# A change to a kernel

A Trainium2 kernel in Tile for eight cores. Each change is traced through the code before it is run; then its result is given, and at the end why.

## The inputs

From the reference program:

~~~python
kernel_name = 'mk_xattn_seq_d2_seqx_r8_f164f6'
~~~

The reference program's inputs, by name, type and shape, before any split over the cores:

~~~text
x: bfloat16 [8, 256, 160]
ctx_768: bfloat16 [8, 512, 96]
L0_xattn_n1_g: bfloat16 [160]
L0_xattn_n1_b: bfloat16 [160]
L0_xattn_q1: bfloat16 [160, 160]
L0_xattn_k1: bfloat16 [160, 160]
L0_xattn_v1: bfloat16 [160, 160]
L0_xattn_o1_w: bfloat16 [160, 160]
L0_xattn_o1_b: bfloat16 [160]
L0_xattn_n2_g: bfloat16 [160]
L0_xattn_n2_b: bfloat16 [160]
L0_xattn_q2: bfloat16 [160, 160]
L0_xattn_k2: bfloat16 [96, 160]
L0_xattn_v2: bfloat16 [96, 160]
L0_xattn_o2_w: bfloat16 [160, 160]
L0_xattn_o2_b: bfloat16 [160]
L0_xattn_n3_g: bfloat16 [160]
L0_xattn_n3_b: bfloat16 [160]
L0_xattn_ff_w1: bfloat16 [160, 1280]
L0_xattn_ff_b1: bfloat16 [1280]
L0_xattn_ff_w2: bfloat16 [640, 160]
L0_xattn_ff_b2: bfloat16 [160]
L1_xattn_Wq: bfloat16 [160, 160]
L1_xattn_Wk: bfloat16 [96, 160]
L1_xattn_Wv: bfloat16 [96, 160]
L1_xattn_Wq_ca: bfloat16 [4, 160]
L1_xattn_Wk_ca: bfloat16 [96, 160]
L1_xattn_Wv_ca: bfloat16 [96, 160]
L1_xattn_Wout: bfloat16 [160, 160]
L1_xattn_b_out: bfloat16 [160]
~~~

## The kernel

This version passes the check below. Parts that the changes do not touch are left out, as marked.

~~~python
from concourse import mybir
import concourse.bass as bass
BF = mybir.dt.bfloat16
F32 = mybir.dt.float32
I32 = mybir.dt.int32
ACTF = mybir.ActivationFunctionType
ALU = mybir.AluOpType
AX = mybir.AxisListType
ET = mybir.EngineType
def input_shard_spec():
    b = ("core_a", "core_b", "hbm")
    return {"x": (b, None, None), "ctx_768": (b, None, None)}
def kernel(tc, ins, outs):
    nc = tc.nc
    out = outs[0]
    L0 = lambda n: ins["L0_xattn_" + n]
    L1 = lambda n: ins["L1_xattn_" + n]
    S8 = 8.0 ** -0.5
    S20 = 20.0 ** -0.5
    G = nc.gpsimd
    V = nc.vector
    A = nc.scalar
    with (
        tc.tile_pool(name="sb", bufs=1) as sb,
        tc.tile_pool(name="pp", bufs=4) as pp,
        tc.psum_pool(name="ps", bufs=1) as psp,
    ):
        def T(name, shape, dt=BF):
            return sb.tile(shape, dt, name=name)
        cnt = [0, 0]
        def PB(bank, shape, dt=F32):
            cnt[0] += 1
            return psp.tile(shape, dt, name="b%d_%d" % (bank, cnt[0]), offset=2048 * bank)
        def MS(shape, dt=F32):
            return PB(7, shape, dt)
        def AV(shape=(128, 512), dt=F32):
            return PB(6, list(shape), dt)
        def SC():
            cnt[1] ^= 1
            return PB(3 - 3 * cnt[1], [128, 3, 512])
        def mm(o, l, r, start=True, stop=True, **kw):
            nc.tensor.matmul(o, l, r, start=start, stop=stop, **kw)
        with tc.manual_schedule(engines={ET.PE, ET.DVE, ET.Activation, ET.Pool}):
            def wload(name, src, bias=None):
                t = T(name, [81 if bias is not None else 80, 2, src.shape[1]])
                SP.dma_start(out=t[0:80], in_=src.rearrange("(k p) n -> p k n", p=80))
                if bias is not None:
                    SP.dma_start(out=t[80:81, 1, :], in_=bias.rearrange("(o n) -> o n", o=1))
                return t
            def gbload(n):
                t = T(n + "gb_b", [80, 2, 2])
                with nc.allow_non_contiguous_dma(reason="tiny"):
                    SP.dma_start(out=t[:, 0, :], in_=L0(n + "_g").rearrange("(k p) -> p k", p=80))
                    SP.dma_start(out=t[:, 1, :], in_=L0(n + "_b").rearrange("(k p) -> p k", p=80))
                return t, T(n + "gb", [80, 2, 2], F32)
            def load(name, src):
                t = T(name, list(src.shape))
                SP.dma_start(out=t[:], in_=src[:, :])
                return t
            SP = nc.sync
# ... lines 61 to 107 left out
            def ln_stats(xin, n):
                st = T("st" + n, [128, 6], F32)
                mv = T("mv" + n, [128, 2], F32)
                rs = T("rs" + n, [128, 1], F32)
                V.bn_stats(st[:], xin)
                V.bn_aggr(mv[:], st[:])
                V.tensor_scalar(rs[:], mv[:, 1:2], 1e-5, None, ALU.add)
                G.tensor_tensor(rs[:], rs[:], nhalf[:], ALU.pow)
                return mv, rs
            def ln_norm(xin, n, mv, rs):
                xn = T("xn" + n, [128, 160])
                V.tensor_scalar(xn[:], xin, mv[:, 0:1], rs[:, 0:1], ALU.subtract, ALU.mult)
                return xn
            def transp80(src, pt, ident_n=128):
                for k in range(2):
                    nc.tensor.transpose(pt[:, k, :], src[:, 80 * k:80 * k + 80], ident[:ident_n, :ident_n])
            def ln_hT(xn, gb, hT, cols, banks):
                if len(banks) == 1:
                    pt = PB(banks[0], [80, 2, 128], BF)
# ... lines 127 to 137 left out
            def rep(w, name):
                r = T(name, [80, 2, 4, 32])
                G.tensor_copy(r[:], w[0:80, :, None, 128:160].to_broadcast([80, 2, 4, 32]))
                reps[id(w)] = r
            def wblk(w, k, blk):
                if blk == 0:
                    return w[0:80, k, 0:128]
                return reps[id(w)][:, k].rearrange("p a b -> p (a b)")
            def projT(ps, w, blk, hT, cols):
                for k in range(2):
                    mm(ps, wblk(w, k, blk), hT[0:80, k, cols], start=(k == 0), stop=(k == 1))
            def qmask(ps, dst):
                V.tensor_tensor(dst, ps[:, None, :].to_broadcast([128, 4, 128]),
                                mask[:, :, None].to_broadcast([128, 4, 128]), ALU.mult)
# ... lines 152 to 185 left out
            qmask(pq1[:], qm1[0][:, 1])
            cnt[1] = 1
            def front():
                ps = MS([128, 256])
                projT(ps[:], k1, 1, h1T, slice(0, 256))
                V.tensor_copy(kT1[:, 1, :], ps[:])
                ps = AV([128, 320])
                for jt in range(2):
                    for k in range(2):
                        mm(ps[:, 160 * jt:160 * jt + 160], h1T[:, k, 128 * jt:128 * jt + 128], v1[0:80, k, :], start=(k == 0), stop=(k == 1))
                V.tensor_copy(va1[:, :, :, 0:8], ps[:].rearrange("p (t h d) -> p t h d", t=2, d=8))
            def rest1():
                for blk in range(2):
                    ps = MS([128, 128])
                    projT(ps[:], q1, blk, h1T, h1)
                    qmask(ps[:], qm1[1][:, blk])
                    yield 1
                ps = MS([128, 512])
                mm(ps[:], k2r[:].rearrange("p a b -> p (a b)"), ctxT[:])
                V.tensor_copy(kT2[:, 1, :], ps[:])
                yield 1
                for c in range(2):
                    ps = MS([128, 320])
                    for t in range(2):
                        mm(ps[:, 160 * t:160 * t + 160], ctxT[:, 128 * (2 * c + t):128 * (2 * c + t) + 128], v2[:])
                    V.tensor_copy(va2[:, 2 * c:2 * c + 2, :, 0:8], ps[:].rearrange("p (t h d) -> p t h d", t=2, d=8))
                    if c == 0:
                        yield 1
            class Att:
                def __init__(self, units, smat, avmat, scale, fin):
                    self.units, self.smat, self.avmat, self.scale, self.fin = units, smat, avmat, scale, fin
                    self.av, self.first = None, True
            tasks = []
            def spawn(gen, at=None):
                try:
                    t = [gen, next(gen), at is not None]
                    tasks.insert(len(tasks) if at is None else at, t)
                    return t
                except StopIteration:
                    pass
            def step(t):
                try:
                    t[1] = next(t[0])
                except StopIteration:
                    tasks.remove(t)
            def pull():
                free, ran = True, False
                for i, t in enumerate(list(tasks)):
                    if t[1] > 0:
                        t[1] -= 1
                        if i == 0 and t[1] < 2:
                            free = False
                    elif free and not ran:
                        step(t)
                        ran = True
            def lazy(gen):
                yield 0
                yield from gen
            def finish(t):
                while t in tasks:
                    step(t)
            def finish_all():
                while tasks:
                    step(tasks[0])
            def groups_of(a):
                gs = [a.units[i:i + 3] for i in range(0, len(a.units), 3)]
                return [Group(a, us, i == len(gs) - 1) for i, us in enumerate(gs)]
            class Group:
                def __init__(self, a, us, last):
                    self.a, self.us, self.last = a, us, last
                def scores(self):
                    self.sc = SC()
                    for s, u in enumerate(self.us):
                        self.a.smat(u, self.sc[:, s, :])
                def consume(self):
                    self.p = pp.tile([128, 3, 512], BF, name="p")
                    m = len(self.us)
                    A.activation(self.p[:, 0:m, :], self.sc[:, 0:m, :], ACTF.Exp, scale=self.a.scale)
                def post(self):
                    a = self.a
                    if a.av is None:
                        a.av = AV([128, 512], F32)
                    for s, u in enumerate(self.us):
                        a.avmat(u, self.p[:, s, :], a)
                    if self.last:
                        spawn(a.fin(a.av), sum(t[2] for t in tasks))
            def stream(items, pre=None, hooks={}):
                n = len(items)
                for it in items[0:2]:
                    it.scores()
                if pre:
                    pre()
                for g, it in enumerate(items):
                    it.consume()
                    last = getattr(it, "last", False)
                    if last:
                        it.post()
                    if g + 2 < n:
                        items[g + 2].scores()
                    if not last and not (g + 1 < n and getattr(items[g + 1], "last", False)):
                        pull()
                    if not last:
                        it.post()
                    if g < n - 1 and not (getattr(items[g + 1], "last", False)):
                        pull()
                    if g in hooks:
                        hooks[g]()
            def attn8(qm, kT, va, njt, fin):
                units = []
                for kk in range(njt):
                    units += [(rg, kk, rg, 0) for rg in range(4)]
                units += [(4, jt, jt % 4, 1) for jt in range(njt)]
                def smat(u, o):
                    g, jt, rg, blk = u
                    r = slice(32 * rg, 32 * rg + 32)
                    mm(o, kT[r, blk, 128 * jt:128 * jt + 128], qm[r, blk, :, :].rearrange("p a b -> p (a b)"))
                def avmat(u, p, a):
                    g, jt, rg, blk = u
                    for lh in range(4):
                        h = 4 * g + lh
                        mm(a.av[:, 9 * h:9 * h + 9], p[:, 128 * lh:128 * lh + 128], va[:, jt, h, :],
                           start=a.first, stop=True, skip_group_check=True)
                        a.first = False
                return Att(units, smat, avmat, S8, fin)
            def norm(av, H, d, n, P=128):
                a3 = av[:P, 0:H * (d + 1)].rearrange("p (h e) -> p h e", e=d + 1)
                rl = T("rl" + n, [P, H], F32)
                V.reciprocal(rl[:], a3[:, :, d])
                o = T("on" + n, [P, H, d])
                V.tensor_tensor(o[:], a3[:, :, 0:d], rl[:, :, None].to_broadcast([P, H, d]), ALU.mult)
                return o[:].rearrange("p h e -> p (h e)")
# ... lines 317 to 319 left out
            def gap20(w, name, rows):
                g = T(name, [rows, 8, 32])
                G.memset(g[:], 0.0)
                G.tensor_copy(g[:, :, 0:20], w[:].rearrange("p (h d) -> p h d", d=20))
                return g[:].rearrange("p h e -> p (h e)")
# ... lines 325 to 331 left out
            E = T("E", [96, 2, 128])
# ... lines 333 to 346 left out
            G.memset(xg[:], 0.0)
            G.memset(xg[:, :, :, 20:21], 1.0)
            qcn = T("qcn", [96, 8, 32])
            qcT = T("qcT", [128, 2, 96])
            wqT = T("wqT", [80, 2, 160])
            kb = T("kb", [80, 2, 8, 4])
            vb = T("vb", [80, 2, 8, 4])
            Mt = T("Mt", [80, 2, 32])
            Nt = T("Nt", [32, 160])
            wqcag = gap20(wqca, "wqcag", 4)
            caT = ctxT[:].rearrange("p (t j) -> p t j", j=128)[:, :, 127]
            oTs = {}
            for n in ("10", "11", "20", "21", "30", "31"):
                oTs[n] = T("oT" + n, [81, 2, 128])
                G.memset(oTs[n][64:81, 1, :], 1.0)
            def otrans(o, n):
                pt = MS([80, 2, 128], BF)
                transp80(o, pt)
                V.tensor_copy(oTs[n][0:80], pt[:])
                return oTs[n]
            def oproj(oT, w, res, xo):
                ps = MS([128, 160])
                mm(ps[:], oT[0:80, 0, :], w[0:80, 0, :], True, False)
                mm(ps[:], oT[0:81, 1, :], w[0:81, 1, :], False, True)
                V.tensor_tensor(xo, ps[:], res, ALU.add)
            def chain(av, n, w, res, xo, gb, gbb, hT, banks, lazily=False):
                if lazily:
                    yield 0
                o = norm(av, 20, 8, n)
                yield 1
                oT = otrans(o, n)
                yield 0
                oproj(oT, w, res, xo)
                mv, rs = ln_stats(xo, n + "n")
                if gbb is not None:
                    V.tensor_copy(gb[:], gbb[:])
                yield 3
                xn = ln_norm(xo, n + "n", mv, rs)
                ln_hT(xn, gb, hT, slice(0, 128), banks)
                yield 0
            x1 = [T("x1%d" % h, [128, 160], F32) for h in range(2)]
            x2 = [T("x2%d" % h, [128, 160], F32) for h in range(2)]
            x3 = [T("x3%d" % h, [128, 160], F32) for h in range(2)]
            h2T = [T("h2T%d" % h, [80, 2, 128]) for h in range(2)]
            qm2 = [T("qm2%d" % h, [128, 2, 4, 128]) for h in range(2)]
# ... lines 392 to 395 left out
            def chain1(hf):
                def f(av):
                    yield from chain(av, "1%d" % hf, o1, x[:, hf, :], x1[hf][:], gb2, gb2b if hf == 0 else None, h2T[hf], ((7, 2), (7,))[hf], hf == 1)
                    for blk in range(2):
                        ps = MS([128, 128])
                        projT(ps[:], q2, blk, h2T[hf], slice(0, 128))
                        qmask(ps[:], qm2[hf][:, blk])
                        if blk == 0:
                            chain1_ready.append(hf)
                            yield 1
                return f
            def chain2(hf):
                def f(av):
                    yield from chain(av, "2%d" % hf, o2, x1[hf][:], x2[hf][:], gb3, gb3b if hf == 0 else None, h3T[hf], ((7,), (7, 5))[hf])
                return f
            spawn_rest = lambda: (front(), spawn(lazy(rest1())))
            stream([g for hf in range(2) for g in groups_of(attn8(qm1[hf], kT1, va1, 2, chain1(hf)))], pre=spawn_rest)
            cA, cB = [t for t in tasks if t[2]]
            for t in [t for t in tasks if not t[2]]:
                finish(t)
            pks = [PB(b, [128, 512]) for b in (0, 1)]
            pvs = [PB(b, [128, 320]) for b in (3, 4)]
            pw = PB(5, [128, 320])
            for blk in range(2):
                mm(pks[blk][:], wkg[:, 128 * blk:128 * blk + 128], ctxT[:])
            for t in range(4):
                mm(pvs[t // 2][:, 160 * (t % 2):160 * (t % 2) + 160], ctxT[:, 128 * t:128 * t + 128], wv[:])
            for blk in range(2):
                A.copy(kT3[:, blk, :], pks[blk][:])
            A.copy(va3[:, 0:2, :, 0:20], pvs[0][:].rearrange("p (t h d) -> p t h d", t=2, d=20))
            step(cA)
            A.copy(va3[:, 2:4, :, 0:20], pvs[1][:].rearrange("p (t h d) -> p t h d", t=2, d=20))
            for blk in range(2):
                mm(pw[:, 160 * blk:160 * blk + 160], sel[:].rearrange("p a b -> p (a b)"), wq[:, blk, :])
            A.copy(wqg[:, :, :, 0:20], pw[:].rearrange("p (b h d) -> p b h d", b=2, d=20))
            step(cA)
            step(cB)
            cnt[1] = 0
            def prepare():
                ps = MS([96, 256])
                mm(ps[:], ca[:], wqcag)
                V.tensor_scalar(qcn[:].rearrange("p h e -> p (h e)"), ps[:], S20, None, ALU.mult)
                yield 1
                pt = MS([80, 2, 160], BF)
                for a in range(2):
                    for b in range(2):
                        nc.tensor.transpose(pt[:, a, 80 * b:80 * b + 80], wq[:, b, 80 * a:80 * a + 80], ident[:80, :80])
                V.tensor_copy(wqT[:], pt[:])
                yield 1
                pt = MS([128, 2, 96], BF)
                for blk in range(2):
                    nc.tensor.transpose(pt[:, blk, :], qcn[:, 4 * blk:4 * blk + 4, :].rearrange("p h e -> p (h e)"), ident[:96, :96])
                V.tensor_copy(qcT[:], pt[:])
                yield 1
                ps = MS([80, 2, 2, 4])
                for i, w in enumerate((wkca, wvca)):
                    for k in range(2):
                        mm(ps[:, i, k, :], w[:, 80 * k:80 * k + 80], caT)
                for i, dst in enumerate((kb, vb)):
                    V.tensor_tensor(dst[:], ps[:, i, :, None, :].to_broadcast([80, 2, 8, 4]),
                                    hmask[:, :, :, None].to_broadcast([80, 2, 8, 4]), ALU.mult)
                yield 1
                ps = MS([80, 512])
                for b in range(2):
                    for a in range(2):
                        mm(ps[:, 32 * b:32 * b + 32], wqT[:, a, 80 * b:80 * b + 80], kb[:, a, :, :].rearrange("p h t -> p (h t)"), start=(a == 0), stop=(a == 1))
                for a in range(2):
                    mm(ps[0:32, 64:224], vb[:, a, :, :].rearrange("p h t -> p (h t)"), wo[0:80, a, :], start=(a == 0), stop=(a == 1))
                V.tensor_scalar(Mt[:].rearrange("p a n -> p (a n)"), ps[:, 0:64], S20, None, ALU.mult)
                V.tensor_copy(Nt[:], ps[0:32, 64:224])
            class FF1:
                def __init__(self, hf, bank):
                    self.hf, self.g, self.a = hf, PB(bank, [128, 2, 512]), PB(bank + 2, [128, 512])
                    self.ge, self.ff = T("ge%d" % hf, [128, 640]), T("ff%d" % hf, [128, 640])
                def mms(self, lo, hi):
                    gf = self.g[:].rearrange("p a b -> p (a b)")
                    for i in range(lo, hi):
                        f = (5, 6, 7, 8, 9, 4, 0, 1, 2, 3)[i]
                        d = gf[:, 128 * i:128 * i + 128] if i < 6 else self.a[:, 128 * (i - 6):128 * (i - 6) + 128]
                        h = h3T[self.hf]
                        mm(d, w1[0:80, 0, 128 * f:128 * f + 128], h[0:80, 0, :], True, False)
                        mm(d, w1[0:81, 1, 128 * f:128 * f + 128], h[0:81, 1, :], False, True)
                def gelu(self):
                    A.activation(self.ge[:], self.g[:].rearrange("p a b -> p (a b)")[:, 0:640], ACTF.Gelu)
                def mult(self):
                    V.tensor_tensor(self.ff[:, 0:512], self.a[:], self.ge[:, 0:512], ALU.mult)
                    V.tensor_tensor(self.ff[:, 512:640], self.g[:, 1, 128:256], self.ge[:, 512:640], ALU.mult)
            xgT = T("xgT", [128, 2, 256])
            qT3 = T("qT3", [128, 2, 256])
            mnx = [T("mnx%d" % h, [96, 2, 4], F32) for h in range(2)]
            def ff2(hf, ff):
                ps = AV([128, 160], F32)
                mm(ps[:], h3T[hf][0:81, 1, :], b2z[:], True, False)
                for f in range(5):
                    mm(ps[:], ff[:, 128 * f:128 * f + 128], w2[:, f, :], start=False, stop=(f == 4))
                V.tensor_tensor(xg[:, hf, :, 0:20], ps[:].rearrange("p (h d) -> p h d", d=20),
                                x2[hf][:].rearrange("p (h d) -> p h d", d=20), ALU.add)
                return ps
            def xfinal(hf, ps):
                V.tensor_tensor(x3[hf][:], ps[:], x2[hf][:], ALU.add)
            def xtrans(hf, bank=7):
                cols = slice(128 * hf, 128 * hf + 128)
                pt = PB(bank, [128, 2, 128], BF)
                for blk in range(2):
                    nc.tensor.transpose(pt[:, blk, :], xg[:, hf, 4 * blk:4 * blk + 4, :].rearrange("p h e -> p (h e)"), ident[:])
                (A.copy if hf == 0 else V.tensor_copy)(xgT[:, :, cols], pt[:])
            def qproj3(hf):
                cols = slice(128 * hf, 128 * hf + 128)
                ps = MS([128, 2, 128])
                for cb in range(2):
                    for rb in range(2):
                        mm(ps[:, cb, :], wqg[:, rb, 4 * cb:4 * cb + 4, :].rearrange("p h e -> p (h e)"), xgT[:, rb, cols],
                           start=(rb == 0), stop=(rb == 1))
                V.tensor_copy(qT3[:, :, cols], ps[:])
            class CaMax:
                def __init__(self, hf, banks, before=None, after=None):
                    self.hf, self.banks, self.before, self.after = hf, banks, before, after
                def scores(self):
                    if self.before:
                        self.before()
                    cols = slice(128 * self.hf, 128 * self.hf + 128)
                    sc = PB(self.banks[0], [128, 3, 512])
                    ps = PB(self.banks[1], [96, 256])
                    for blk in range(2):
                        for lh in range(4):
                            r = slice(32 * lh, 32 * lh + 32)
                            d = sc[0:96, lh, 128 * blk:128 * blk + 128] if lh < 3 else ps[:, 128 * blk:128 * blk + 128]
                            mm(d, qcT[r, blk, :], xgT[r, blk, cols])
                    m = mnx[self.hf]
                    V.tensor_reduce(m[:, :, 0:3].rearrange("p b l -> p l b"), sc[0:96, :, 0:256].rearrange("p l (b j) -> p l b j", b=2),
                                    AX.X, ALU.max, negate=True)
                    V.tensor_reduce(m[:, :, 3], ps[:].rearrange("p (b j) -> p b j", b=2), AX.X, ALU.max, negate=True)
                    if self.after:
                        self.after()
                def consume(self):
                    cnt[1] ^= 1
                def post(self):
                    pass
            fA = []
            def early_ff():
                fA.append(FF1(0, 3 - 3 * (1 - cnt[1])))
                fA[0].mms(0, 2)
            spawn(lazy(prepare()))
            stream([g for hf in range(2) for g in groups_of(attn8(qm2[hf], kT2, va2, 4, chain2(hf)))], hooks={12: early_ff})
            for t in [t for t in tasks if not t[2]]:
                finish(t)
            cB = tasks[0]
            fA = fA[0]
            lo = 3 - 3 * (1 - cnt[1])
            fA.mms(2, 6)
            fA.gelu()
            step(cB)
            fA.mms(6, 10)
            step(cB)
            fA.mult()
            step(cB)
            ps = ff2(0, fA.ff)
            xfinal(0, ps)
            finish(cB)
            xtrans(0, lo)
            fB = FF1(1, 3 - lo)
            fB.mms(0, 3)
            CaMax(0, (lo, 6)).scores()
            qproj3(0)
            fB.mms(3, 6)
            fB.gelu()
            fB.mms(6, 10)
            fB.mult()
            ps = ff2(1, fB.ff)
            cnt[1] = (0 if lo == 0 else 1)
            p2T = T("p2T", [32, 256])
            qcm = T("qcm", [128, 2, 96])
            def ca_query():
                V.tensor_tensor(qcn[:, :, 20:21], mnx[0][:].rearrange("p b l -> p (b l)")[:, :, None],
                                mnx[1][:].rearrange("p b l -> p (b l)")[:, :, None], ALU.min)
                pt = MS([128, 2, 96], BF)
                for blk in range(2):
                    nc.tensor.transpose(pt[:, blk, :], qcn[:, 4 * blk:4 * blk + 4, :].rearrange("p h e -> p (h e)"), ident[:96, :96])
                V.tensor_copy(qcm[:], pt[:])
            ca_av = []
            class CaGroup:
                def __init__(self, hs, first):
                    self.hs, self.first = hs, first
                def scores(self):
                    self.sc = SC()
                    for blk in range(2):
                        for jt in range(2):
                            for s, lh in enumerate(self.hs):
                                r = slice(32 * lh, 32 * lh + 32)
                                c = 96 * (2 * blk + jt)
                                mm(self.sc[:, s, c:c + 96], xgT[r, blk, 128 * jt:128 * jt + 128], qcm[r, blk, :])
                def consume(self):
                    m = len(self.hs)
                    self.p = pp.tile([128, 3, 512], BF, name="p")
                    A.activation(self.p[:, 0:m, 0:384], self.sc[:, 0:m, 0:384], ACTF.Exp)
                def post(self):
                    first = self.first
                    if first:
                        ca_av.append(MS([96, 512]))
                    av = ca_av[0]
                    for s, lh in enumerate(self.hs):
                        for blk in range(2):
                            h = 4 * blk + lh
                            for jt in range(2):
                                c = 96 * (2 * blk + jt)
                                mm(av[0:96, 21 * h:21 * h + 21], self.p[:, s, c:c + 96], xg[:, jt, h, 0:21],
                                   start=first, stop=True, skip_group_check=True)
                                first = False
                    if not self.first:
                        ca_av.append(spawn(ca_tail(), 0))
            def ca_tail():
                c1 = norm(ca_av[0], 8, 20, "ca", 96)
                yield 0
                pt = MS([80, 2, 96], BF)
                transp80(c1, pt, 96)
                c1T = T("c1T", [80, 2, 96])
                V.tensor_copy(c1T[:], pt[:])
                yield 0
                p2s = MS([96, 8, 4])
                for k in range(2):
                    mm(p2s[:].rearrange("p h t -> p (h t)"), c1T[:, k, :], Mt[:, k, :], start=(k == 0), stop=(k == 1))
                mx = T("mx", [96, 8], F32)
                V.tensor_reduce(mx[:], p2s[:], AX.X, ALU.max)
                sd = T("sd", [96, 8, 4], F32)
                V.tensor_tensor(sd[:], p2s[:], mx[:, :, None].to_broadcast([96, 8, 4]), ALU.subtract)
                pe = T("pe", [96, 8, 4], F32)
                A.activation(pe[:], sd[:], ACTF.Exp)
                sm = T("sm", [96, 8], F32)
                V.tensor_reduce(sm[:], pe[:], AX.X, ALU.add)
                rsm = T("rsm", [96, 8], F32)
                V.reciprocal(rsm[:], sm[:])
                p2 = T("p2", [96, 8, 4])
                V.tensor_tensor(p2[:], pe[:], rsm[:, :, None].to_broadcast([96, 8, 4]), ALU.mult)
                yield 1
                pq = MS([32, 256])
                mm(pq[:], p2[:].rearrange("p h t -> p (h t)"), E[:].rearrange("p h j -> p (h j)"))
                V.tensor_copy(p2T[:], pq[:])
            mine = T("mine", [128, 2, 160])
            def attn20(hf, fin):
                cols = slice(128 * hf, 128 * hf + 128)
                def smat(h, o):
                    r = slice(32 * (h % 4), 32 * (h % 4) + 32)
                    for jt in range(4):
                        mm(o[:, 128 * jt:128 * jt + 128], kT3[r, h // 4, 128 * jt:128 * jt + 128], qT3[r, h // 4, cols])
                def avmat(h, p, a):
                    for jt in range(4):
                        mm(a.av[:, 21 * h:21 * h + 21], p[0:127, 128 * jt:128 * jt + 128], va3[0:127, jt, h, :],
                           start=a.first, stop=True, skip_group_check=True)
                        a.first = False
                return Att(list(range(8)), smat, avmat, S20, fin)
            def fin3(hf):
                def f(av):
                    o = norm(av, 8, 20, "3%d" % hf)
                    yield 0
                    oT = otrans(o, "3%d" % hf)
                    if hf == 0:
                        yield 0
                        oproj(oT, wo, x3[0][:], x3[0][:])
                return f
            gA, gB = [groups_of(attn20(hf, fin3(hf))) for hf in range(2)]
            smax = CaMax(1, (3 - lo, 7), lambda: (xtrans(1), xfinal(1, ps)), lambda: qproj3(1))
            c0, c1 = CaGroup((0, 1, 2), True), CaGroup((3,), False)
            c0s = c0.scores
            c0.scores = lambda: (ca_query(), c0s())
            stream([gA[0], smax, gA[1], gA[2], c0, c1] + gB)
            while tasks:
                for t in list(tasks):
                    step(t)
            pa, po = PB(0, [128, 160]), PB(1, [128, 160])
            oT = oTs["31"]
            mm(po[:], oT[0:80, 0, :], wo[0:80, 0, :], True, False)
            mm(po[:], oT[0:81, 1, :], wo[0:81, 1, :], False, False)
            mm(pa[:], p2T[:, 0:128], Nt[:])
            mm(po[:], p2T[:, 128:256], Nt[:], False, True)
            V.tensor_tensor(mine[:, 0, :], pa[:], x3[0][:], ALU.add)
            V.tensor_tensor(mine[:, 1, :], po[:], x3[1][:], ALU.add)
        every = T("every", [128, 8, 320])
        with tc.collective(replica_groups=[list(range(8))], shared_outs=[every[:]], sems=1) as cc:
            (recv,) = cc.sems
            inc = cc.remote_dma_broadcast_einops(every[:], mine[:].rearrange("p h d -> p (h d)"), remote_sem=recv,
                                                 repeat="R p f -> S p R f")
            cc.wait_inc(recv, inc, acquire=[every[:]])
        nc.sync.dma_start(out=out[:, :, :].rearrange("r (p h) d -> p r (h d)", h=2), in_=every[:])
~~~

## The check

Each version is built for the chip and then run in the instruction-level simulator with its race detector on. The run must end, and the outputs must be finite and agree with the reference within bounds. A version can fail by a data race, a semaphore race, a deadlock, NaN or inf, wrong values, a read of memory that it has not written, or a refusal by the build. The simulator fills memory that was never written with NaN and refuses most reads of bytes that still belong to an earlier tile. Tile gives a tile its slot at its first write; tiles of one tag take their slots in the order in which the code first writes them, while other ready work may be reordered; a deadlock over slots is found when the kernel is built. The race detector takes semaphore waits and drains, with what follows from them, as order. Queue order serves between TensorE's matmuls and transposes, except in the row-tile case below; on another engine it does not order a compute instruction's write after an earlier compute instruction's read, whatever the distance. It also counts as data races, when nothing orders them, two engines on one PSUM bank and 32-partition quadrant, reads included; two matmuls from different row tiles of one tiling mode into one bank and quadrant; and two Pool instructions in which different Q7 cores both read or both write the same 16 partitions, the cores being counted from each operand's start partition. A wait on an engine's compute instruction covers its earlier compute instructions. Most reads of SBUF or PSUM bytes last written under another tensor's name are refused, padding included.

## Change 1, to the kernel above

~~~diff
--- before.py
+++ after.py
@@ -203,14 +203,11 @@
                 ps = MS([128, 512])
                 mm(ps[:], k2r[:].rearrange("p a b -> p (a b)"), ctxT[:])
                 V.tensor_copy(kT2[:, 1, :], ps[:])
-                yield 1
-                for c in range(2):
-                    ps = MS([128, 320])
-                    for t in range(2):
-                        mm(ps[:, 160 * t:160 * t + 160], ctxT[:, 128 * (2 * c + t):128 * (2 * c + t) + 128], v2[:])
-                    V.tensor_copy(va2[:, 2 * c:2 * c + 2, :, 0:8], ps[:].rearrange("p (t h d) -> p t h d", t=2, d=8))
-                    if c == 0:
-                        yield 1
+            def values(bank, w, va, d, c, copy):
+                ps = PB(bank, [128, 320])
+                for t in range(2):
+                    mm(ps[:, 160 * t:160 * t + 160], ctxT[:, 128 * (2 * c + t):128 * (2 * c + t) + 128], w[:])
+                return lambda: copy(va[:, 2 * c:2 * c + 2, :, 0:d], ps[:].rearrange("p (t h d) -> p t h d", t=2, d=d))
             class Att:
                 def __init__(self, units, smat, avmat, scale, fin):
                     self.units, self.smat, self.avmat, self.scale, self.fin = units, smat, avmat, scale, fin
@@ -364,8 +361,8 @@
                 transp80(o, pt)
                 V.tensor_copy(oTs[n][0:80], pt[:])
                 return oTs[n]
-            def oproj(oT, w, res, xo):
-                ps = MS([128, 160])
+            def oproj(oT, w, res, xo, bank=7):
+                ps = PB(bank, [128, 160])
                 mm(ps[:], oT[0:80, 0, :], w[0:80, 0, :], True, False)
                 mm(ps[:], oT[0:81, 1, :], w[0:81, 1, :], False, True)
                 V.tensor_tensor(xo, ps[:], res, ALU.add)
@@ -373,7 +370,7 @@
                 if lazily:
                     yield 0
                 o = norm(av, 20, 8, n)
-                yield 1
+                yield 0
                 oT = otrans(o, n)
                 yield 0
                 oproj(oT, w, res, xo)
@@ -413,25 +410,28 @@
             cA, cB = [t for t in tasks if t[2]]
             for t in [t for t in tasks if not t[2]]:
                 finish(t)
-            pks = [PB(b, [128, 512]) for b in (0, 1)]
-            pvs = [PB(b, [128, 320]) for b in (3, 4)]
-            pw = PB(5, [128, 320])
-            for blk in range(2):
-                mm(pks[blk][:], wkg[:, 128 * blk:128 * blk + 128], ctxT[:])
-            for t in range(4):
-                mm(pvs[t // 2][:, 160 * (t % 2):160 * (t % 2) + 160], ctxT[:, 128 * t:128 * t + 128], wv[:])
-            for blk in range(2):
-                A.copy(kT3[:, blk, :], pks[blk][:])
-            A.copy(va3[:, 0:2, :, 0:20], pvs[0][:].rearrange("p (t h d) -> p t h d", t=2, d=20))
+            lo = 3 * cnt[1]
+            pks = [PB(lo + b, [128, 512]) for b in range(2)]
+            mm(pks[0][:], wkg[:, 0:128], ctxT[:])
             step(cA)
-            A.copy(va3[:, 2:4, :, 0:20], pvs[1][:].rearrange("p (t h d) -> p t h d", t=2, d=20))
-            for blk in range(2):
-                mm(pw[:, 160 * blk:160 * blk + 160], sel[:].rearrange("p a b -> p (a b)"), wq[:, blk, :])
-            A.copy(wqg[:, :, :, 0:20], pw[:].rearrange("p (b h d) -> p b h d", b=2, d=20))
+            A.copy(kT3[:, 0, :], pks[0][:])
             step(cA)
+            mm(pks[1][:], wkg[:, 128:256], ctxT[:])
+            A.copy(kT3[:, 1, :], pks[1][:])
+            values(lo + 2, v2, va2, 8, 0, A.copy)()
             step(cB)
-            cnt[1] = 0
+            cnt[1] ^= 1
             def prepare():
+                values(7, v2, va2, 8, 1, V.tensor_copy)()
+                yield 1
+                for c in range(2):
+                    values(7, wv, va3, 20, c, V.tensor_copy)()
+                    yield 1
+                ps = MS([128, 320])
+                for blk in range(2):
+                    mm(ps[:, 160 * blk:160 * blk + 160], sel[:].rearrange("p a b -> p (a b)"), wq[:, blk, :])
+                V.tensor_copy(wqg[:, :, :, 0:20], ps[:].rearrange("p (b h d) -> p b h d", b=2, d=20))
+                yield 1
                 ps = MS([96, 256])
                 mm(ps[:], ca[:], wqcag)
                 V.tensor_scalar(qcn[:].rearrange("p h e -> p (h e)"), ps[:], S20, None, ALU.mult)
@@ -479,6 +479,7 @@
                     A.activation(self.ge[:], self.g[:].rearrange("p a b -> p (a b)")[:, 0:640], ACTF.Gelu)
                 def mult(self):
                     V.tensor_tensor(self.ff[:, 0:512], self.a[:], self.ge[:, 0:512], ALU.mult)
+                def mult2(self):
                     V.tensor_tensor(self.ff[:, 512:640], self.g[:, 1, 128:256], self.ge[:, 512:640], ALU.mult)
             xgT = T("xgT", [128, 2, 256])
             qT3 = T("qT3", [128, 2, 256])
@@ -499,38 +500,22 @@
                 for blk in range(2):
                     nc.tensor.transpose(pt[:, blk, :], xg[:, hf, 4 * blk:4 * blk + 4, :].rearrange("p h e -> p (h e)"), ident[:])
                 (A.copy if hf == 0 else V.tensor_copy)(xgT[:, :, cols], pt[:])
-            def qproj3(hf):
+            def qproj3(hf, copy):
                 cols = slice(128 * hf, 128 * hf + 128)
                 ps = MS([128, 2, 128])
                 for cb in range(2):
                     for rb in range(2):
                         mm(ps[:, cb, :], wqg[:, rb, 4 * cb:4 * cb + 4, :].rearrange("p h e -> p (h e)"), xgT[:, rb, cols],
                            start=(rb == 0), stop=(rb == 1))
-                V.tensor_copy(qT3[:, :, cols], ps[:])
-            class CaMax:
-                def __init__(self, hf, banks, before=None, after=None):
-                    self.hf, self.banks, self.before, self.after = hf, banks, before, after
-                def scores(self):
-                    if self.before:
-                        self.before()
-                    cols = slice(128 * self.hf, 128 * self.hf + 128)
-                    sc = PB(self.banks[0], [128, 3, 512])
-                    ps = PB(self.banks[1], [96, 256])
-                    for blk in range(2):
-                        for lh in range(4):
-                            r = slice(32 * lh, 32 * lh + 32)
-                            d = sc[0:96, lh, 128 * blk:128 * blk + 128] if lh < 3 else ps[:, 128 * blk:128 * blk + 128]
-                            mm(d, qcT[r, blk, :], xgT[r, blk, cols])
-                    m = mnx[self.hf]
-                    V.tensor_reduce(m[:, :, 0:3].rearrange("p b l -> p l b"), sc[0:96, :, 0:256].rearrange("p l (b j) -> p l b j", b=2),
-                                    AX.X, ALU.max, negate=True)
-                    V.tensor_reduce(m[:, :, 3], ps[:].rearrange("p (b j) -> p b j", b=2), AX.X, ALU.max, negate=True)
-                    if self.after:
-                        self.after()
-                def consume(self):
-                    cnt[1] ^= 1
-                def post(self):
-                    pass
+                copy(qT3[:, :, cols], ps[:])
+            def ca_scores(hf, banks):
+                cols = slice(128 * hf, 128 * hf + 128)
+                ps = [PB(b, [96, 2, 128]) for b in banks]
+                for blk in range(2):
+                    for lh in range(4):
+                        r = slice(32 * lh, 32 * lh + 32)
+                        mm(ps[lh][:, blk, :], qcT[r, blk, :], xgT[r, blk, cols])
+                return [lambda lh=lh: V.tensor_reduce(mnx[hf][:, :, lh], ps[lh][:], AX.X, ALU.max, negate=True) for lh in range(4)]
             fA = []
             def early_ff():
                 fA.append(FF1(0, 3 - 3 * (1 - cnt[1])))
@@ -542,29 +527,53 @@
             cB = tasks[0]
             fA = fA[0]
             lo = 3 - 3 * (1 - cnt[1])
-            fA.mms(2, 6)
+            hi = 3 - lo
+            fA.mms(2, 5)
+            step(cB)
+            fA.mms(5, 6)
             fA.gelu()
+            fA.mms(6, 8)
             step(cB)
-            fA.mms(6, 10)
-            step(cB)
+            fA.mms(8, 10)
             fA.mult()
             step(cB)
+            fA.mult2()
             ps = ff2(0, fA.ff)
             xfinal(0, ps)
             finish(cB)
+            fB = FF1(1, hi)
+            fB.mms(0, 4)
             xtrans(0, lo)
-            fB = FF1(1, 3 - lo)
-            fB.mms(0, 3)
-            CaMax(0, (lo, 6)).scores()
-            qproj3(0)
-            fB.mms(3, 6)
+            fB.mms(4, 6)
             fB.gelu()
+            m0 = ca_scores(0, (lo, lo + 1, lo + 2, 6))
             fB.mms(6, 10)
+            for f in m0:
+                f()
             fB.mult()
-            ps = ff2(1, fB.ff)
-            cnt[1] = (0 if lo == 0 else 1)
+            fB.mult2()
+            qproj3(0, V.tensor_copy)
             p2T = T("p2T", [32, 256])
+            mine = T("mine", [128, 2, 160])
             qcm = T("qcm", [128, 2, 96])
+            class G3:
+                def __init__(self, hf, heads, bank):
+                    self.hf, self.heads = hf, heads
+                    cols = slice(128 * hf, 128 * hf + 128)
+                    self.sc = PB(bank, [128, 3, 512])
+                    for s, h in enumerate(heads):
+                        r = slice(32 * (h % 4), 32 * (h % 4) + 32)
+                        for jt in range(4):
+                            mm(self.sc[:, s, 128 * jt:128 * jt + 128], kT3[r, h // 4, 128 * jt:128 * jt + 128], qT3[r, h // 4, cols])
+                def exp(self):
+                    m = len(self.heads)
+                    self.p = pp.tile([128, 3, 512], BF, name="p")
+                    A.activation(self.p[:, 0:m, :], self.sc[:, 0:m, :], ACTF.Exp, scale=S20)
+                def av(self, av):
+                    for s, h in enumerate(self.heads):
+                        for jt in range(4):
+                            mm(av[:, 21 * h:21 * h + 21], self.p[0:127, s, 128 * jt:128 * jt + 128], va3[0:127, jt, h, :],
+                               start=(h == 0 and jt == 0), stop=True, skip_group_check=True)
             def ca_query():
                 V.tensor_tensor(qcn[:, :, 20:21], mnx[0][:].rearrange("p b l -> p (b l)")[:, :, None],
                                 mnx[1][:].rearrange("p b l -> p (b l)")[:, :, None], ALU.min)
@@ -572,102 +581,96 @@
                 for blk in range(2):
                     nc.tensor.transpose(pt[:, blk, :], qcn[:, 4 * blk:4 * blk + 4, :].rearrange("p h e -> p (h e)"), ident[:96, :96])
                 V.tensor_copy(qcm[:], pt[:])
-            ca_av = []
-            class CaGroup:
-                def __init__(self, hs, first):
-                    self.hs, self.first = hs, first
-                def scores(self):
-                    self.sc = SC()
-                    for blk in range(2):
-                        for jt in range(2):
-                            for s, lh in enumerate(self.hs):
-                                r = slice(32 * lh, 32 * lh + 32)
-                                c = 96 * (2 * blk + jt)
-                                mm(self.sc[:, s, c:c + 96], xgT[r, blk, 128 * jt:128 * jt + 128], qcm[r, blk, :])
-                def consume(self):
-                    m = len(self.hs)
-                    self.p = pp.tile([128, 3, 512], BF, name="p")
-                    A.activation(self.p[:, 0:m, 0:384], self.sc[:, 0:m, 0:384], ACTF.Exp)
-                def post(self):
-                    first = self.first
-                    if first:
-                        ca_av.append(MS([96, 512]))
-                    av = ca_av[0]
-                    for s, lh in enumerate(self.hs):
-                        for blk in range(2):
-                            h = 4 * blk + lh
-                            for jt in range(2):
-                                c = 96 * (2 * blk + jt)
-                                mm(av[0:96, 21 * h:21 * h + 21], self.p[:, s, c:c + 96], xg[:, jt, h, 0:21],
-                                   start=first, stop=True, skip_group_check=True)
-                                first = False
-                    if not self.first:
-                        ca_av.append(spawn(ca_tail(), 0))
-            def ca_tail():
-                c1 = norm(ca_av[0], 8, 20, "ca", 96)
-                yield 0
-                pt = MS([80, 2, 96], BF)
-                transp80(c1, pt, 96)
-                c1T = T("c1T", [80, 2, 96])
-                V.tensor_copy(c1T[:], pt[:])
-                yield 0
-                p2s = MS([96, 8, 4])
-                for k in range(2):
-                    mm(p2s[:].rearrange("p h t -> p (h t)"), c1T[:, k, :], Mt[:, k, :], start=(k == 0), stop=(k == 1))
-                mx = T("mx", [96, 8], F32)
-                V.tensor_reduce(mx[:], p2s[:], AX.X, ALU.max)
-                sd = T("sd", [96, 8, 4], F32)
-                V.tensor_tensor(sd[:], p2s[:], mx[:, :, None].to_broadcast([96, 8, 4]), ALU.subtract)
-                pe = T("pe", [96, 8, 4], F32)
-                A.activation(pe[:], sd[:], ACTF.Exp)
-                sm = T("sm", [96, 8], F32)
-                V.tensor_reduce(sm[:], pe[:], AX.X, ALU.add)
-                rsm = T("rsm", [96, 8], F32)
-                V.reciprocal(rsm[:], sm[:])
-                p2 = T("p2", [96, 8, 4])
-                V.tensor_tensor(p2[:], pe[:], rsm[:, :, None].to_broadcast([96, 8, 4]), ALU.mult)
-                yield 1
-                pq = MS([32, 256])
-                mm(pq[:], p2[:].rearrange("p h t -> p (h t)"), E[:].rearrange("p h j -> p (h j)"))
-                V.tensor_copy(p2T[:], pq[:])
-            mine = T("mine", [128, 2, 160])
-            def attn20(hf, fin):
-                cols = slice(128 * hf, 128 * hf + 128)
-                def smat(h, o):
-                    r = slice(32 * (h % 4), 32 * (h % 4) + 32)
-                    for jt in range(4):
-                        mm(o[:, 128 * jt:128 * jt + 128], kT3[r, h // 4, 128 * jt:128 * jt + 128], qT3[r, h // 4, cols])
-                def avmat(h, p, a):
-                    for jt in range(4):
-                        mm(a.av[:, 21 * h:21 * h + 21], p[0:127, 128 * jt:128 * jt + 128], va3[0:127, jt, h, :],
-                           start=a.first, stop=True, skip_group_check=True)
-                        a.first = False
-                return Att(list(range(8)), smat, avmat, S20, fin)
-            def fin3(hf):
-                def f(av):
-                    o = norm(av, 8, 20, "3%d" % hf)
-                    yield 0
-                    oT = otrans(o, "3%d" % hf)
-                    if hf == 0:
-                        yield 0
-                        oproj(oT, wo, x3[0][:], x3[0][:])
-                return f
-            gA, gB = [groups_of(attn20(hf, fin3(hf))) for hf in range(2)]
-            smax = CaMax(1, (3 - lo, 7), lambda: (xtrans(1), xfinal(1, ps)), lambda: qproj3(1))
-            c0, c1 = CaGroup((0, 1, 2), True), CaGroup((3,), False)
-            c0s = c0.scores
-            c0.scores = lambda: (ca_query(), c0s())
-            stream([gA[0], smax, gA[1], gA[2], c0, c1] + gB)
-            while tasks:
-                for t in list(tasks):
-                    step(t)
-            pa, po = PB(0, [128, 160]), PB(1, [128, 160])
+            def ca_av(av, p, lh, first):
+                for blk in range(2):
+                    h = 4 * blk + lh
+                    for jt in range(2):
+                        c = 96 * (2 * blk + jt)
+                        mm(av[0:96, 21 * h:21 * h + 21], p[:, c:c + 96], xg[:, jt, h, 0:21],
+                           start=first, stop=True, skip_group_check=True)
+                        first = False
+            ps = ff2(1, fB.ff)
+            a0 = G3(0, (0, 1, 2), lo)
+            a0.exp()
+            a1 = G3(0, (3, 4, 5), hi)
+            a1.exp()
+            xfinal(1, ps)
+            xtrans(1)
+            m1 = ca_scores(1, (lo, lo + 1, lo + 2, 6))
+            qproj3(1, A.copy)
+            for f in (m1[3], m1[0], m1[1], m1[2]):
+                f()
+            a2 = G3(0, (6, 7), hi)
+            a2.exp()
+            avA = AV()
+            a0.av(avA)
+            ca_query()
+            a1.av(avA)
+            s3, sm = PB(7, [128, 384]), PB(hi, [128, 3, 512])
+            for blk in range(2):
+                for jt in range(2):
+                    for lh in (3, 0, 1, 2):
+                        r = slice(32 * lh, 32 * lh + 32)
+                        c = 96 * (2 * blk + jt)
+                        d = s3[:, c:c + 96] if lh == 3 else sm[:, lh, c:c + 96]
+                        mm(d, xgT[r, blk, 128 * jt:128 * jt + 128], qcm[r, blk, :])
+            p3, pm = T("p3", [128, 384]), T("pm", [128, 3, 384])
+            A.activation(p3[:], s3[:], ACTF.Exp)
+            A.activation(pm[:], sm[:, :, 0:384], ACTF.Exp)
+            a2.av(avA)
+            o = norm(avA, 8, 20, "30")
+            b0 = G3(1, (0, 1, 2), lo)
+            b0.exp()
+            pt = PB(6, [80, 2, 128], BF)
+            transp80(o, pt)
+            V.tensor_copy(oTs["30"][0:80], pt[:])
+            cav = MS([96, 512])
+            ca_av(cav, p3, 3, True)
+            for lh in range(3):
+                ca_av(cav, pm[:, lh, :], lh, False)
+            b1 = G3(1, (3, 4, 5), hi)
+            c1 = norm(cav, 8, 20, "ca", 96)
+            oproj(oTs["30"], wo, x3[0][:], x3[0][:], 6)
+            b1.exp()
+            pt = MS([80, 2, 96], BF)
+            transp80(c1, pt, 96)
+            c1T = T("c1T", [80, 2, 96])
+            V.tensor_copy(c1T[:], pt[:])
+            avB = AV()
+            b0.av(avB)
+            p2s = MS([96, 8, 4])
+            for k in range(2):
+                mm(p2s[:].rearrange("p h t -> p (h t)"), c1T[:, k, :], Mt[:, k, :], start=(k == 0), stop=(k == 1))
+            mx = T("mx", [96, 8], F32)
+            V.tensor_reduce(mx[:], p2s[:], AX.X, ALU.max)
+            sd = T("sd", [96, 8, 4], F32)
+            V.tensor_tensor(sd[:], p2s[:], mx[:, :, None].to_broadcast([96, 8, 4]), ALU.subtract)
+            b2 = G3(1, (6, 7), lo)
+            pe = T("pe", [96, 8, 4], F32)
+            A.activation(pe[:], sd[:], ACTF.Exp)
+            b2.exp()
+            b1.av(avB)
+            sme = T("sme", [96, 8], F32)
+            V.tensor_reduce(sme[:], pe[:], AX.X, ALU.add)
+            rsm = T("rsm", [96, 8], F32)
+            V.reciprocal(rsm[:], sme[:])
+            p2 = T("p2", [96, 8, 4])
+            V.tensor_tensor(p2[:], pe[:], rsm[:, :, None].to_broadcast([96, 8, 4]), ALU.mult)
+            pq = MS([32, 256])
+            mm(pq[:], p2[:].rearrange("p h t -> p (h t)"), E[:].rearrange("p h j -> p (h j)"))
+            V.tensor_copy(p2T[:], pq[:])
+            pa, po = PB(hi, [128, 160]), PB(hi + 1, [128, 160])
+            mm(pa[:], p2T[:, 0:128], Nt[:])
+            V.tensor_tensor(mine[:, 0, :], pa[:], x3[0][:], ALU.add)
+            b2.av(avB)
+            o = norm(avB, 8, 20, "31")
+            pt = MS([80, 2, 128], BF)
+            transp80(o, pt)
             oT = oTs["31"]
+            V.tensor_copy(oT[0:80], pt[:])
             mm(po[:], oT[0:80, 0, :], wo[0:80, 0, :], True, False)
             mm(po[:], oT[0:81, 1, :], wo[0:81, 1, :], False, False)
-            mm(pa[:], p2T[:, 0:128], Nt[:])
             mm(po[:], p2T[:, 128:256], Nt[:], False, True)
-            V.tensor_tensor(mine[:, 0, :], pa[:], x3[0][:], ALU.add)
             V.tensor_tensor(mine[:, 1, :], po[:], x3[1][:], ALU.add)
         every = T("every", [128, 8, 320])
         with tc.collective(replica_groups=[list(range(8))], shared_outs=[every[:]], sems=1) as cc:
~~~

### Trace

1. Hunks in order.
 - `rest1` loses its va2 part. `values(bank, ...)` is new: one [128,320] F32 tile in `bank`, then a copy into va2 or va3.
 - `oproj` gains `bank=7`.
 - `chain`'s first yield goes from 1 to 0.
 - Between the streams: pks in banks lo, lo+1; va2 chunk 0 in lo+2; `cnt[1] ^= 1`. `prepare` takes over va2 chunk 1, va3 and wqg, all in bank 7.
 - `mult` is split. `qproj3` takes `copy`. `CaMax` becomes `ca_scores`, four one-bank tiles.
 - The tail becomes straight-line code: G3, `ca_av`, new SBUF tiles p3, pm, sme, banks lo.., hi.., 6, 7.

2. Bank parity after stream 1. `attn8` with njt=2 has 10 units, so 4 groups per half and 8 `SC()` calls from cnt[1]=1: banks 3, 0, ..., the eighth at 0, cnt back to 1. `lo = 3*cnt[1]` = 3. pks go to banks 3 and 4, values to bank 5, all left by the seventh group, whose Exp precedes. `cA` has `ln_hT` banks (7, 2), no clash with 3 to 5. `cnt[1]` becomes 0, so stream 2 starts at bank 0, as with the old `cnt[1] = 0`.

3. Stream 1 pacing. Does `rest1` write qm1[1] before group 4's scores at g=2? Its steps fall at the first pulls of g=0 and g=1, giving blk 0 and blk 1. Both are done. `cA` spawns at g=3 with value 0: pull 1 otrans, pull 2 oproj and yield 3, pull 3 gives 2 and lets rest1 write kT2, then 1, then 0. After the stream the first `step(cA)` runs ln_norm and ln_hT, the second blk 0 of qm2[0]; `step(cB)` runs the lazily held norm, which reads bank 6 before stream 2's first AV.

4. Is va2[:, 2:4] written before it is read? `units` puts jt=2 first at unit 8, in group 2, read by its `post()` at g=2. Tasks are [cA(1), cB(0), prep(0)].
 - g=0: cA 1→0 blocks; the second pull ends cA.
 - g=1: cB otrans, then cB oproj and `yield 3`.
 - g=2, first pull: cB 3→2; `t[1] < 2` is false, so free stays True and prep steps into `values(7, v2, va2, 8, 1, V.tensor_copy)()`. Only afterwards does `it.post()` run for group 2.
 The write precedes the read by one pull. Groups 0 and 1 use jt 0 and 1 only, filled by `A.copy`.

5. Later pulls of stream 2. g=2 second: cB 1. g=3: cB 0, then ln_norm/ln_hT. g=4: cB writes qm2[1] blk 0, then 1→0. g=5 scores group 7, whose units need blk 0 only: present. Group 6's post spawns chain2(0); the following pull writes blk 1. g=7: otrans, oproj; g=8: prep va3 chunk 0; g=9 second pull: h3T[0]; g=10: chain ends, then va3 chunk 1; g=11: wqg. Hook 12's `fA[0].mms(0, 2)` therefore finds h3T[0] written. The rest of prepare is finished right after the stream, before any use of qcT, Mt or Nt.

6. Feed-forward banks. Fourteen groups return cnt to 0, so lo=0, hi=3; group 12 used banks 0-2, already exponentiated at the hook. fA is g in 0-1, a in 2. mms(2,5) and (5,6) fill i=2..5; `gelu` reads columns 0:640, i=0..4. mms(6,8) and (8,10) precede `mult`; `mult2` reads i=5. h3T[1]'s ln_hT uses banks (7, 5); group 13's Exp has freed 5. fB takes 3, 4 and 5 afterwards, its `a` first written in mms(6,10). `xtrans(0, lo)` takes bank 0 after mult2, the last reader of fA.g.

7. `ca_scores(0, (0, 1, 2, 6))`: row tile 32*lh writes its own bank per lh, so no two row tiles meet. Bank 6 held ff2(0)'s ps, read last by `xfinal(0, ps)`. Each reduce maps [96,2,128] to [96,2]; `lh=lh` binds early. All four run before `ff2(1)` takes bank 6 and a0 takes 0-2.

8. Tail, bank by bank.
 - 0-2: a0, m1[0..2], b0, b2. Each is read out by Exp or reduce before the next first write.
 - 3-5: fB, a1, a2, sm, b1, then pa (3) and po (4). Readers precede in order.
 - 6: ff2(1) ps (xfinal(1, ps) comes before m1), m1[3], avA from a0.av to norm, pt, oproj's ps, avB until norm. Nothing intervenes in either av span.
 - 7: xtrans, qproj3(1), ca_query pt, s3, cav, c1 pt, p2s, pq, pt. p2s is last read by `sd`, before pq.
 No tile is touched after its successor's first write, so program order gives no slot cycle.

9. Row tiles and collisions in G3: heads (3,4,5) use rows 96, 0, 32 in three separate banks; (6,7) rows 64, 96 in two. s3/sm likewise give each lh one bank. The K=32 `p2T` matmul into po follows K=80 ones; those are not two row tiles of one mode, and PE writes land in issue order, as the Trainium skill states. ACT and DVE sharing a bank occurs only across tile handovers, which Tile orders.

10. Accumulation. In avA only h=0, jt=0 has start; it clears the bank's bits, and each other head's first matmul overwrites where bits are clear, as the Trainium skill's PSUM rules describe. b0 does likewise. In cav, `first` is True once, for lh=3, and 96 partitions fill three whole quadrants.

11. Slots of `p`: a0, a1, a2, b0 fill four; b1 needs a0's, whose `a0.av` is earlier; b2 needs a1's, also earlier. p3 and pm add 768+2304 bytes per partition; no total can be formed. On names, "30", "31", "ca", sme and mine are each made once.

12. Data sources: `ca_query` needs mnx[0] and mnx[1], all eight reduces precede. qT3's second half, by `A.copy`, precedes b0. x3[0] is updated by oproj before pa's add; x3[1] by xfinal(1). oTs["30"] and ["31"] keep row 80 from the memset. ln_hT is partly left out and is not judged.

13. No fault was followed to a failure. The riskiest access is group 2's read of va2[:, 2], closed by cB's `yield 3` letting prep run in the pull just before that post. The forecast is a pass, with residual doubt over space and unseen lines.

Verdict before the run: it passes the check (chance of passing: 84 in 100).

### Result

The version passed the check.

## Why change 1 passed

A near version deadlocked:

~~~text
concourse.bass_interp.DeadlockException: Deadlock detected!
Tile b0_83_986 (needed by I-987, InstMatmult from kernel.py::42) is waiting for a slot of tag 'offset=0 bytes=6144 bufs=1 align_bytes=32' of pool 'ps' (bufs=1); live tiles on the bytes of that tag's free slots: b1_78_956, b2_79_957.
If tiles on the same bytes must be live at the same time, give one of them other bytes, for example with offset= or a larger ring window.
Core 0, ins I-988, InstMatmult from kernel.py::42 deadlocked waiting for instruction I-987, InstMatmult from kernel.py::42 to start in instruction I-988
[cut]
~~~

From that version to this one:

~~~diff
--- before.py
+++ after.py
@@ -547,11 +547,11 @@
             fB.mms(4, 6)
             fB.gelu()
+            m0 = ca_scores(0, (lo, lo + 1, lo + 2, 6))
             fB.mms(6, 10)
+            for f in m0:
+                f()
             fB.mult()
             fB.mult2()
-            m0 = ca_scores(0, (lo, lo + 1, lo + 2, 6))
             qproj3(0, V.tensor_copy)
-            m0[0]()
-            m0[3]()
             p2T = T("p2T", [32, 256])
             mine = T("mine", [128, 2, 160])
@@ -597,6 +597,4 @@
             xfinal(1, ps)
             xtrans(1)
-            m0[1]()
-            m0[2]()
             m1 = ca_scores(1, (lo, lo + 1, lo + 2, 6))
             qproj3(1, A.copy)
~~~

The handover that the near version broke is on banks 0 to 2, since `lo` is 0. `ca_scores(0, (lo, lo + 1, lo + 2, 6))` leaves three one-bank tiles there, and `a0 = G3(0, (0, 1, 2), lo)` next claims all three banks (3 × 512 × 4 = 6144 bytes). In this version `for f in m0:` / `f()` issues all four reduces before `fB.mult()`, so every `m0` tile has had its last read before `a0`'s first matmul.

The near version called `m0[1]()` and `m0[2]()` only after `xtrans(1)`. The message fits: `b0_83_986`, 6144 bytes at offset 0, waits in I-987 while `b1_78_956` and `b2_79_957` are live. The numbers agree with the order of the `PB` calls: with 78 and 79 as the second and third `m0` tiles, the fourth is 80, `qproj3(0)` takes 81, `ff2(1)` 82 and `a0` 83.

The cycle is likely this: on VectorE the two reduces stand behind the copy of `xtrans(1)`, which needs transposes that stand behind I-987 on TensorE, with both engines in the `manual_schedule`. The message names the slot wait, not that VectorE link. The rule, from the message, is that a tile gets its slot only once the live tiles on those bytes are released. The kernel before the change reduced inside `CaMax.scores`, right after its matmuls.

The trace in hindsight. The forecast was right. Step 7 decided it with "All four run before `ff2(1)` takes bank 6 and a0 takes 0-2", and step 8 gave the general form: no tile is touched after its successor's first write. The last sentence of step 9 holds only for the tail: `gelu` on ScalarE and `mult2` on VectorE read one bank of the same `g` tile, in order because `mult2` needs `ge`. The near message confirms step 6's `lo`=0. Step 13 ranked the read of va2[:, 2] as riskiest; the place where the near version failed was the `m0` handover, which step 7 had already closed. The pass settles the doubt about space that step 11 left open, and the unseen part of `ln_hT` as far as the check goes. Nothing was run on a chip.

To carry over. When reduces are returned as deferred calls and the work is reordered by hand, check that each deferred read is issued before the first write of the next tile on the same PSUM bytes, or at least that it does not stand behind work that needs that write.
